# A change to a kernel

A Trainium2 kernel in raw Bass. Each change is traced through the code before it is run; then its result is given, and at the end why.

## The inputs

From the reference program:

~~~python
kernel_name = 'mk_decoder_postln_d1_seqx_r4_ecc4c3'
~~~

The reference program's inputs, by name, type and shape:

~~~text
x: float32 [32, 256, 256]
ctx_1024: float32 [32, 120, 256]
fside_1xSxS2_0: float32 [1, 256, 120]
L0_attn_Wq: float32 [256, 256]
L0_attn_Wk: float32 [16, 256]
L0_attn_Wv: float32 [16, 256]
L0_xattn_W1: float32 [256, 256]
L0_xattn_b1: float32 [256]
L0_xattn_W2: float32 [256, 256]
L0_xattn_b2: float32 [256]
L0_ffn_Wg: float32 [8, 256]
L0_ffn_W1: float32 [8, 1024, 256]
L0_ffn_b1: float32 [8, 1024]
L0_ffn_Wo: float32 [256, 512]
L0_ffn_bo: float32 [256]
~~~

## The kernel

This version passes the check below. Parts that the changes do not touch are left out, as marked.

~~~python
from contextlib import ExitStack
import numpy as np
import concourse.bass as bass
from concourse import mybir
F32 = mybir.dt.float32
BF16 = mybir.dt.bfloat16
F32R = mybir.dt.float32r
U32 = mybir.dt.uint32
ALU = mybir.AluOpType
ACT = mybir.ActivationFunctionType
AX = mybir.AxisListType
P = 128
EPS = 1e-5
# ... lines 14 to 17 left out
class Step:
    def __init__(self, j, r):
        self.j, self.r = j, r
    def back(self, k):
        return Step(self.j, self.r - k)
    @property
    def fixed(self):
        return isinstance(self.j, int)
    @property
    def n(self):
        return 4 * self.j + self.r
    @property
    def half(self):
        return 2 * self.j + self.r // 2
    @property
    def s2(self):
        return self.r % 2
    @property
    def s4(self):
        return self.r % 4
def attention(nc, ctx, io, dram):
    B, S, D = io["x"].shape
# ... lines 40 to 43 left out
    QC = S // P
    E = io["wg_t"].shape[1]
# ... lines 46 to 48 left out
    GROUP = 4 * SC
    NGROUP = B // 4
    STRIDE = dram["stride"]
    def sb(name, shape, dt=F32):
        return ctx.enter_context(nc.sbuf_tensor(name, shape, dt))
    def ps(name, shape, dt=F32):
        return ctx.enter_context(nc.psum_tensor(name, shape, dt))
    def sem(name):
        return ctx.enter_context(nc.semaphore(name))
    qstack = sb("qstack", [P, 4, NH, S], BF16)
    with (nc.sbuf_tensor("w1", [P, DC, D], F32) as w1, nc.sbuf_tensor("w2t", [P, DC, D], F32) as w2t,
          nc.sbuf_tensor("wc", [P, DC, D], F32) as wc, nc.sbuf_tensor("gram", [P, DC, D], F32) as gram,
          nc.sbuf_tensor("ctx_t", [P, DC, 2, GROUP], F32) as ctx_t):
# ... lines 62 to 69 left out
    ident = sb("ident", [P, P])
    ident_b = sb("ident_b", [P, P], BF16)
    neg_half = sb("neg_half", [P, QC])
    neg_one = sb("neg_one", [P, QC])
    eps_c = sb("eps_c", [P, QC])
# ... lines 75 to 111 left out
    csum = sb("csum", [P, 2, QC])
    crec = sb("crec", [P, 2, QC])
    cprob_t = sb("cprob_t", [SC, 2, S])
# ... lines 115 to 117 left out
    mv2 = sb("mv2", [P, 2, QC, 2])
    vare2 = sb("vare2", [P, 2, QC])
# ... lines 120 to 126 stand in the diff
    top = sb("top", [P, 2, QC, 8])
    topi = sb("topi", [P, 2, QC, 8], U32)
    topf = sb("topf", [P, 2, QC, 2])
    gneg = sb("gneg", [P, 2, QC])
    gexp = sb("gexp", [P, 2, QC, E])
# ... lines 132 to 136 left out
    before = sb("before", [P, P], BF16)
# ... lines 138 to 142 left out
    base = dram["base"]
# ... lines 144 to 163 left out
    sm = {n: sem(n) for n in names}
    def wait(eng, name, value):
        if isinstance(value, int) and value <= 0:
            return
        eng.wait_ge(sm[name], value)
    def done(b, per=1, k=None):
        k = per if k is None else k
        return per * b.n + k
    def active(b):
        return not b.fixed or 0 <= b.n < B
    def clamp(b):
        return Step(0, B - 1) if b.fixed and b.n >= B else b
    def pipeline(eng, step):
        for r in range(8):
            step(Step(0, r))
        with eng.Fori(2, B // 4) as j:
            for r in range(4):
                step(Step(j, r))
        for r in range(7):
            step(Step(B // 4, r))
# ... lines 184 to 191 left out
    block = ctx.enter_context(nc.Block())
    @block.sync
    def _(sp):
# ... lines 195 to 197 left out
        for k in range(KROWS // DK):
            sp.dma_start(wk[:, :, k * DK:(k + 1) * DK],
                         io["wk_t"].rearrange("(c p) o -> p c o", p=P)).then_inc(sm["projections_loaded"], 16)
# ... lines 201 to 210 left out
        def load_experts(t):
            H2 = dram["b1"].shape[1] // E
            if t.n == B + 1:
                sp.dma_start(dram["bo"][:, :], io["bo"].unsqueeze(0).to_broadcast([P, D])
                             ).then_inc(dram["biases_loaded"], 16)
                for e in range(E):
                    sp.dma_start(dram["b1"][:, e * H2:(e + 1) * H2], io["f1_b"][e].unsqueeze(0).to_broadcast([P, H2])
                                 ).then_inc(dram["biases_loaded"], 16)
            if t.n == B + 3:
                wait(sp, "pv_done", 4 * B)
                wait(sp, "exp_done", UNITS * B)
                for e in range(E):
                    sp.dma_start(dram["w1_raw"][:, :, e * H2:(e + 1) * H2],
                                 io["f1_t"][e].rearrange("(c p) h -> p c h", p=P)
                                 ).then_inc(dram["w1_loaded"][e], 16)
        def load_xt(b):
            if active(b):
                wait(sp, "kv_projected", done(b.back(2)))
                sp.dma_start(xt[:, b.s2], io["x_t"][bass.ds(b.n, 1)].rearrange("o (c p) s -> p (o c) s", p=P)
                             ).then_inc(sm[f"xt_loaded{b.s2}"], 16)
        def step(t):
# ... lines 232 to 242 stand in the diff
                wait(sp, "y1_ready", done(b.back(2)))
                sp.dma_start(xres[:, b.s2], io["x"][bass.ds(b.n, 1)].rearrange("o (c p) d -> p (o c) d", p=P)
                             ).then_inc(sm[f"xres_loaded{b.s2}"], 16)
            b = t.back(4)
            if active(b):
                wait(sp, "cross_out", done(b.back(2)))
                sp.dma_start(ctxv[:, b.s2], io["context"][bass.ds(b.n, 1)].rearrange("o k d -> (o k) d")
                             ).then_inc(sm[f"ctxv_loaded{b.s2}"], 16)
            b = t.back(2)
            if active(b):
                wait(sp, "m_copied", done(b))
                sp.dma_start(qstack[KROWS:KROWS + MROWS, b.s4], mrows[:, b.s2]).then_inc(sm[f"m_stacked{b.s2}"], 16)
            b = t
            if active(b):
                wait(sp, "q1_cast", done(b))
                wait(sp, "q_split", done(b, 2))
                sp.dma_start(dram["q"][b.s2].rearrange("t (c p) s -> p t c s", p=P), qpart[:, b.s2]
                             ).then_inc(sm["q_stored"], 16)
                wait(sp, "q_stored", done(b, 16))
                wait(sp, "scored", done(b.back(4), UNITS))
                for i, part in enumerate(QPART):
                    sp.dma_start(qstack[i * DK:(i + 1) * DK, b.s4],
                                 dram["q"][b.s2, part].rearrange("(h d) s -> d h s", d=DK)
                                 ).then_inc(sm[f"q_stacked{b.s2}"], 16)
            if t.fixed:
                load_experts(t)
        pipeline(sp, step)
        for s in range(2):
            sp.wait_ge(sm[f"x2_stored{s}"], 16 * (B // 2))
    @block.gpsimd
    def _(pool):
        pool.memset(ident[:, :], 0.0).then_inc(sm["pool_chain"], 1)
        pool.memset(neg_half[:, :], -0.5)
        pool.memset(neg_one[:, :], -1.0)
        pool.memset(eps_c[:, :], EPS)
        pool.memset(all_ones[:, :], 1.0)
        pool.memset(before[:, :], 1.0)
# ... lines 280 to 286 stand in the diff
        pool.iota(iota_e[:, :, :], pattern=[[0, QC], [1, E]], base=0, channel_multiplier=0,
                  allow_small_or_imprecise_dtypes=True)
# ... lines 289 to 291 left out
        pool.affine_select(out=ident[:, :], in_=ident[:, :], compare_op=ALU.not_equal, fill=1.0, base=0,
                           pattern=[[-1, P]], channel_multiplier=1).then_inc(sm["pool_chain"], 1)
        pool.wait_ge(sm["pool_chain"], 3)
        pool.affine_select(out=before[:, :], in_=before[:, :], compare_op=ALU.is_gt, fill=0.0, base=0,
                           pattern=[[1, P]], channel_multiplier=-1)
        pool.tensor_copy(ident_b[:, :], ident[:, :]).then_inc(sm["consts_made"], 1)
        def rstd(b, var, mv, vare, nmean, out, shift, ready):
            wait(pool, var, done(b))
            pool.tensor_tensor(vare[:, b.s2], mv[:, b.s2, :, 1], eps_c[:, :], ALU.add)
            pool.tensor_tensor(nmean[:, b.s2], mv[:, b.s2, :, 0], neg_one[:, :], ALU.mult).then_inc(sm[ready], 1)
            wait(pool, ready, 3 * b.n + 1)
            pool.tensor_tensor(out[:, b.s2], vare[:, b.s2], neg_half[:, :], ALU.pow).then_inc(sm[ready], 1)
            wait(pool, ready, 3 * b.n + 2)
            pool.tensor_tensor(shift[:, b.s2], nmean[:, b.s2], out[:, b.s2], ALU.mult).then_inc(sm[ready], 1)
        def step(t):
            b7, b6, b4 = t.back(7), t.back(6), t.back(4)
            if active(b6):
                rstd(b6, "var2_ready", mv2, vare2, nmean2, rstd2, shift2, "rstd2_ready")
            if active(t):
                wait(pool, "q_rest", done(t))
                wait(pool, "q_stored", done(t.back(2), 16))
                pool.tensor_tensor(qpart[:, t.s2, 1], qrest[:, t.s2], one_c[:, :].unsqueeze(2).to_broadcast([P, DC, S]),
                                   ALU.mult).then_inc(sm["q_split"], 1)
                wait(pool, "slots_ready", done(b7))
                wait(pool, "q_split", 2 * t.n + 1)
                pool.tensor_tensor(qpart[:, t.s2, 2], qrest[:, t.s2], qpart[:, t.s2, 1], ALU.subtract
                                   ).then_inc(sm["q_split"], 1)
            if active(b7):
                if not active(t):
                    wait(pool, "slots_ready", done(b7))
                for c in range(QC):
                    for k in range(2):
                        pool.indirect_dma_start(
                            out=dram["lists"], out_offset=bass.IndirectOffsetOnAxis(
                                ap=slots[:, b7.s2, 2 * c + k:2 * c + k + 1], axis=0),
                            in_=x2[:, b7.s2, c, :], in_offset=None).then_inc(sm[f"dispatched{b7.s2}"], 16)
            if active(b4):
                wait(pool, "att_normed", done(b4, 2))
                wait(pool, f"xres_loaded{b4.s2}", 16 * b4.half + 16)
                pool.tensor_tensor(y1[:, b4.s2], att[:, b4.s2], xres[:, b4.s2], ALU.add).then_inc(sm["y1_ready"], 1)
                rstd(b4, "var1_ready", mv1, vare1, nmean1, rstd1, shift1, "rstd1_ready")
# ... lines 333 to 336 left out
    def _(pe):
# ... lines 338 to 409 left out
        def step(t):
            b1, b2, b3, b4, b5, b6 = (t.back(k) for k in range(1, 7))
# ... lines 412 to 530 left out
    def _(act):
        copy = nc.scalar.copy
# ... lines 533 to 560 left out
        def step(t):
            b2, b3, b4, b5, b6 = (t.back(k) for k in range(2, 7))
            for u in range(UNITS):
# ... lines 564 to 592 left out
                if u == 7 and active(b5):
# ... lines 594 to 596 left out
                    for c in range(QC):
                        last = nc.scalar.activation(cprob[:, b5.s2, c, :], cscore[:, b5.s2, c, :], ACT.Exp,
                                                    bias=cnegmax[:, b5.s2, c:c + 1],
# ... lines 600 to 605 left out
                if u == 11 and active(b6):
                    wait(act, "gate_max", done(b6))
                    wait(act, "comb_ready", done(b6.back(2)))
                    for c in range(QC):
                        nc.scalar.activation(gexp[:, b6.s2, c, :], logits[:, b6.s2, c, :], ACT.Exp,
                                             bias=gneg[:, b6.s2, c:c + 1], accum_out=gsum[:, b6.s2, c:c + 1])
                        last = nc.scalar.activation(gtop[:, b6.s2, c, :], top[:, b6.s2, c, 0:2], ACT.Exp,
                                                    bias=gneg[:, b6.s2, c:c + 1])
# ... lines 614 to 638 left out
    def _(dve):
# ... lines 640 to 654 left out
        def stats(y, out, b, name):
# ... lines 656 to 689 left out
        def step(t):
            b1, b2, b4, b5, b6, b7 = (t.back(k) for k in (1, 2, 4, 5, 6, 7))
            gate = lambda k: dve.wait_ge(sm["gate_link"], done(b6, 7, k))
            for u in range(UNITS):
# ... lines 694 to 785 left out
                if u == 12 and active(b6):
                    wait(dve, "gate_exp", done(b6))
                    v.scalar_tensor_tensor(gden[:, b6.s2], gsum[:, b6.s2], GATE_EPS, gtop[:, b6.s2, :, 0], ALU.mult,
                                           ALU.add).then_inc(sm["gate_link"], 1)
# ... lines 790 to 799 left out
                if u == 13 and active(b5):
                    wait(dve, "cross_exp", done(b5))
                    v.reciprocal(crec[:, b5.s2], csum[:, b5.s2]).then_inc(sm["crec_ready"], 1)
# ... lines 803 to 805 left out
                if u == 14 and active(b5):
                    wait(dve, "crec_ready", done(b5))
                    wait(dve, "cross_out", done(b5))
                    for c in range(QC):
                        last = v.scalar_tensor_tensor(y2[:, b5.s2, c, :], psA[:, c * D:(c + 1) * D],
                                                      crec[:, b5.s2, c:c + 1], x1[:, b5.s2, c, :], ALU.mult, ALU.add)
                    last.then_inc(sm["y2_ready"], 1)
            if t.fixed and t.n == 0:
                copy_vectors()
            for g in context_group(t, UNITS):
                copy_keybias(g)
            if active(b6):
# ... lines 818 to 828 stand in the diff
                now, then = base[:, b6.s2, :], base[:, 1 - b6.s2, :]
                v.tensor_tensor(place[:, b6.s2], count[:, 0:QC, :], now.unsqueeze(1).to_broadcast([P, QC, E]), ALU.add)
                v.tensor_tensor(then, count[:, QC, :], now, ALU.add).then_inc(sm["slot_link"], 1)
# ... lines 832 to 852 stand in the diff
    wo_lo = sb("wo_lo", [P, HC, D], F32R)
    cnt = sb("cnt", [P, E])
# ... lines 855 to 859 left out
    number = sb("number", [P, TILES])
    past = sb("past", [P, TILES])
    rowf = sb("rowf", [P, TILES])
    expf = sb("expf", [P, TILES])
    row_tab = sb("row_tab", [P, TILES], I32)
    exp_tab = sb("exp_tab", [P, TILES], I32)
    pad_place = sb("pad_place", [P, E])
    pad_rows = sb("pad_rows", [P, E], U32)
    pad = sb("pad", [P, ROW])
    partition = sb("partition", [P, 1])
    with nc.sbuf_tensor("wo_raw", [P, HC, D], F32) as wo_raw:
# ... lines 871 to 897 stand in the diff
            return
# ... lines 899 to 914 stand in the diff
        eng.wait_ge(sm["w1_rounded"], e + 1)
# ... lines 916 to 933 stand in the diff
        pool.memset(pad[:, :], 0.0).then_inc(sm["consts_made2"], 1)
        pool.iota(partition[:, :], pattern=[[0, 1]], base=0, channel_multiplier=1, allow_small_or_imprecise_dtypes=True)
# ... lines 936 to 949 stand in the diff
                ap=pad_rows[:, e:e + 1], axis=0), in_=pad[:, :], in_offset=None).then_inc(sm["pads_written"], 16)
# ... lines 951 to 972 stand in the diff
        pe.wait_ge(sm["consts_made2"], 2)
        pe.wait_ge(sm["tables_ready"], 2)
# ... lines 975 to 977 left out
        def product(out, hi, lo, w_hi, w_lo, chunks, columns, lo_ready):
            for k in range(chunks):
                part = slice(k * P, (k + 1) * P)
                mm(out, hi[:, part], w_hi[:, k, columns], start=k == 0, stop=False)
                mm(out, hi[:, part], w_lo[:, k, columns], start=False, stop=False)
            lo_ready()
            for k in range(chunks):
                last = mm(out, lo[:, k * P:(k + 1) * P], w_hi[:, k, columns], start=False, stop=k == chunks - 1)
            return last
        def load_expert(i):
            return pe.value_load(exp_tab[0:1, bass.ds(i.n, 1)], min_val=0, max_val=E - 1)
        ahead = []
        def step(t):
# ... lines 991 to 1028 stand in the diff
        act.wait_ge(sm["wo_loaded"], 16)
        copy(wo_hi[:, :, :], wo_raw[:, :, :]).then_inc(sm["wo_rounded"], 1)
        for e in range(E):
# ... lines 1032 to 1053 stand in the diff
        links = 0
        def link(ins):
            nonlocal links
# ... lines 1057 to 1059 left out
        dve.wait_ge(sm["consts_made2"], 2)
        last = base[:, 0, :]
        link(v.tensor_scalar(pad_place[:, :], last, partition[:, :], None, ALU.add))
        v.tensor_copy(pad_rows[:, :], pad_place[:, :]).then_inc(sm["pad_rows_ready"], 1)
# ... lines 1064 to 1068 left out
        for e in range(1, E):
            link(v.tensor_tensor(upto[:, e:e + 1], upto[:, e - 1:e], ntile[:, e:e + 1], ALU.add))
        link(v.tensor_scalar(skip[:, :], ntile[:, :], -float(P), float(STRIDE), ALU.mult, ALU.add))
        link(v.tensor_scalar(rowf[:, :], number[:, :], float(P), None, ALU.mult))
        link(v.memset(expf[:, :], 0.0))
        for e in range(E):
            link(v.tensor_scalar(past[:, :], number[:, :], upto[:, e:e + 1], None, ALU.is_ge))
            link(v.scalar_tensor_tensor(rowf[:, :], past[:, :], skip[:, e:e + 1], rowf[:, :], ALU.mult, ALU.add))
            link(v.tensor_tensor(expf[:, :], expf[:, :], past[:, :], ALU.add))
        v.tensor_scalar(row_tab[:, :], rowf[:, :], float(E * STRIDE), None, ALU.min).then_inc(sm["tables_ready"], 1)
        v.tensor_scalar(exp_tab[:, :], expf[:, :], float(E - 1), None, ALU.min).then_inc(sm["tables_ready"], 1)
        dve.wait_ge(sm["tables_ready"], 2)
        dve.wait_ge(sm["wo_rounded"], 1)
        v.tensor_tensor(wo_lo[:, :, :], wo_raw[:, :, :], wo_hi[:, :, :].bitcast(F32), ALU.subtract
                        ).then_inc(sm["wo_split"], 1)
        for e in range(E):
            if e not in POOL_SPLITS:
                split_w1(v, dve, e, "w1_split")
        dve.wait_ge(sm["w1_split"], E - len(POOL_SPLITS))
# ... lines 1088 to 1224 stand in the diff
    H2 = io["f1_b"].shape[1]
    T = B * S
    stride = T + P
# ... lines 1228 to 1235 stand in the diff
            "biases_loaded": ctx.enter_context(nc.semaphore("biases_loaded")),
            "w1_loaded": [ctx.enter_context(nc.semaphore(f"w1_loaded{e}")) for e in range(E)],
            "stride": stride,
            "out": out,
# ... lines 1240 to 1246 stand in the diff
    from concourse import bacc
    from concourse.bass_utils import run_bass_kernel_spmd
    a = {k: np.asarray(v) for k, v in inputs.items()}
    D = a["x"].shape[2]
# ... lines 1251 to 1270 left out
    arrays, io = {}, {}
    for name, array in laid.items():
        array = np.ascontiguousarray(array)
        arrays[f"in_{name}"] = array
        io[name] = nc.dram_tensor(f"in_{name}", array.shape, mybir.dt.from_np(array.dtype), kind="ExternalInput").ap()
    out = nc.dram_tensor("out", a["x"].shape, F32, kind="ExternalOutput").ap()
    decoder_layer(nc, io, out)
    result = run_bass_kernel_spmd(nc, [arrays], core_ids=[0])
    return result.results[0]["out"]
~~~

## The check

Each version is built for the chip and then run in the instruction-level simulator with its race detector on. The run must end, and the outputs must be finite and agree with the reference within bounds. A version can fail by a data race, a semaphore race, a deadlock, NaN or inf, wrong values, a read of memory that it has not written, or a refusal by the build. The simulator fills memory that was never written with NaN and refuses most reads of bytes that still belong to an earlier tile.

## Change 1, to the kernel above

~~~diff
--- before.py
+++ after.py
@@ -120,7 +120,7 @@
     nmean2 = sb("nmean2", [P, 2, QC])
     rstd2 = sb("rstd2", [P, 2, QC])
     shift2 = sb("shift2", [P, 2, QC])
-    ROW = D + E + 1
+    ROW = D + E + 2
     x2 = sb("x2", [P, 2, QC, ROW])
     x2t = sb("x2t", [P, 2, DC, S])
     logits = sb("logits", [P, 2, QC, E])
@@ -232,11 +232,11 @@
             load_xt(t)
             if t.fixed and t.n == 0:
                 load_setup()
-            b = t.back(6)
+            b = t.back(7)
             if active(b):
-                wait(sp, "x2_ready", done(b))
-                rows = dram["sum"][0:B * S, :].rearrange("(b s) d -> b s d", s=S)[bass.ds(b.n, 1)]
-                sp.dma_start(rows.rearrange("o (c p) d -> p (o c) d", p=P), x2[:, b.s2, :, 0:D]
+                wait(sp, "comb_ready", done(b))
+                rows = dram["sum"].rearrange("(b s) d -> b s d", s=S)[bass.ds(b.n, 1)]
+                sp.dma_start(rows.rearrange("o (c p) d -> p (o c) d", p=P), x2[:, b.s2, :, 0:D + E]
                              ).then_inc(sm[f"x2_stored{b.s2}"], 16)
             b = t.back(3)
             if active(b):
@@ -280,7 +280,7 @@
         pool.iota(base[:, 0, :], pattern=[[STRIDE, E]], base=0, channel_multiplier=0,
                   allow_small_or_imprecise_dtypes=True)
         for s in range(2):
-            pool.iota(x2[:, s, :, D + E], pattern=[[P, QC]], base=s * S, channel_multiplier=1,
+            pool.iota(x2[:, s, :, D + E], pattern=[[2 * P, QC]], base=2 * s * S, channel_multiplier=2,
                       allow_small_or_imprecise_dtypes=True)
         pool.memset(one_c[:, :], 1.0)
         pool.memset(ones_row[:, :], 1.0)
@@ -818,11 +818,11 @@
                 gate(7)
                 wait(dve, "hot_ready", done(b6))
                 for c in range(QC):
-                    last = v.scalar_tensor_tensor(x2[:, b6.s2, c, D:D + E], gexp[:, b6.s2, c, :],
+                    v.scalar_tensor_tensor(x2[:, b6.s2, c, D:D + E], gexp[:, b6.s2, c, :],
                                                   gden[:, b6.s2, c:c + 1], hotsum[:, b6.s2, c, :], ALU.mult, ALU.mult)
-                last.then_inc(sm["comb_ready"], 1)
+                v.tensor_copy(x2[:, b6.s2, :, D + E + 1], topf[:, b6.s2, :, 0]).then_inc(sm["comb_ready"], 1)
                 if not b6.fixed or b6.n >= 2:
-                    v.tensor_scalar(x2[:, b6.s2, :, D + E], x2[:, b6.s2, :, D + E], float(2 * S), None, ALU.add)
+                    v.tensor_scalar(x2[:, b6.s2, :, D + E], x2[:, b6.s2, :, D + E], float(4 * S), None, ALU.add)
                 wait(dve, "counted", done(b6))
                 wait(dve, "slot_link", 3 * b6.n - 2)
                 count = psB[:, 0:3 * E].rearrange("p (c e) -> p c e", e=E)
@@ -832,21 +832,29 @@
         pipeline(dve, step)
 def experts(nc, ctx, io, dram):
     base = dram["base"]
-    T, D = dram["sum"].shape
-    T -= P
+    T = dram["sum"].shape[0]
+    D = io["x"].shape[2]
     E, _, H2 = io["f1_t"].shape
     H = H2 // 2
     DC, HC = D // P, H // P
-    ROW = D + E + 1
+    ROW = dram["lists"].shape[1]
+    ID, FIRST = D + E, D + E + 1
     STRIDE = dram["stride"]
     TILES = 2 * T // P + E
+    QC = 2
+    PAIRS = T // (QC * P)
     def sb(name, shape, dt=F32):
         return ctx.enter_context(nc.sbuf_tensor(name, shape, dt))
     def ps(name, shape, dt=F32):
         return ctx.enter_context(nc.psum_tensor(name, shape, dt))
     I32 = mybir.dt.int32
+    with (nc.sbuf_tensor("rows", [P, 4, QC, 2 * H], F32) as rows, nc.sbuf_tensor("row_sum", [P, 4, H], F32) as row_sum,
+          nc.sbuf_tensor("x2in", [P, 4, QC, D + E], F32) as x2in, nc.sbuf_tensor("y", [P, 4, QC, D], F32) as y):
+        pass
     w1_lo = sb("w1_lo", [P, DC, E * H2], F32R)
     ident = sb("ident2", [P, P])
+    with nc.sbuf_tensor("result", [P, 4, QC, D], F32) as result:
+        pass
     w1_hi = sb("w1_hi", [P, DC, E * H2], F32R)
     w1_raw, b1, bo = dram["w1_raw"], dram["b1"], dram["bo"]
     wo_hi = sb("wo_hi", [P, HC, D], F32R)
@@ -871,27 +879,40 @@
         pass
     xe = sb("xe", [P, 4, ROW])
     hb = sb("hb", [P, 2, H])
-    g = sb("g", [P, 2, H])
+    g = sb("g", [P, 4, H])
     sig = sb("sig", [P, 2, H])
-    yb = sb("yb", [P, 2, D])
-    y = sb("y", [P, 2, D])
     xet_hi = sb("xet_hi", [P, 2, DC * P], F32R)
     xet_lo = sb("xet_lo", [P, 2, DC * P], F32R)
     gt_hi = sb("gt_hi", [P, 2, HC * P], F32R)
     gt_lo = sb("gt_lo", [P, 2, HC * P], F32R)
-    weight = sb("weight", [P, 4, 1])
-    token = sb("token", [P, 4], U32)
-    psX = ps("psX", [P, 512])
-    psG = ps("psG", [P, 512])
+    away = sb("away", [P, 4])
+    slot = sb("slot", [P, 4], U32)
+    csum = sb("csum2", [P, 2, QC])
+    stats = sb("stats3", [P, 4, QC, 6])
+    mv = sb("mv3", [P, 4, QC, 2])
+    vare = sb("vare3", [P, 4, QC])
+    rstd = sb("rstd3", [P, 4, QC])
+    nmean = sb("nmean3", [P, 4, QC])
+    shift = sb("shift3", [P, 4, QC])
+    neg_one = sb("neg_one3", [P, QC])
+    eps_c = sb("eps3", [P, QC])
+    neg_half = sb("neg_half3", [P, QC])
+    psX = ps("psX", [P, 2, 512])
     psHa = ps("psHa", [P, 2, 512])
     psHb = ps("psHb", [P, 2, 512])
-    psY = ps("psY", [P, 2, 512])
+    psG = psHa
+    psY = psHb
     names = ["wo_loaded", "w1_split_pool", "consts_made2", "pads_written", "table_link", "tables_ready", "pad_rows_ready",
              "xe_loaded0", "xe_loaded1", "xe_loaded2", "xe_loaded3",
-             "x_transposed", "b_product", "a_product", "g_transposed", "y_product",
+             "x_transposed", "b_product", "a_product",
              "w1_rounded", "w1_split", "wo_rounded", "wo_split",
-             "xet_rounded", "xet_split", "sig_ready", "gt_rounded", "gt_split",
-             "hb_ready", "ha_ready", "g_ready", "yb_ready", "y_ready", "token_ready", "summed"]
+             "xet_rounded", "xet_split", "sig_ready", "away_ready",
+             "hb_ready", "ha_ready", "g_ready", "g_stored0", "g_stored1", "g_stored2", "g_stored3",
+             "rows_loaded0", "rows_loaded1", "rows_loaded2", "rows_loaded3",
+             "x2_loaded0", "x2_loaded1", "x2_loaded2", "x2_loaded3",
+             "rows_added", "g_transposed", "gt_rounded", "gt_split", "y_product", "csum_ready", "x2_biased", "y_ready",
+             "stats3_ready", "var3_ready", "rstd3_ready", "normed",
+             "result_stored0", "result_stored1", "result_stored2", "result_stored3"]
     sm = {n: ctx.enter_context(nc.semaphore(n)) for n in names}
     def wait(eng, name, value):
         if isinstance(value, int) and value <= 0:
@@ -899,16 +920,26 @@
         eng.wait_ge(sm[name], value)
     def done(i, per=1):
         return per * (i.n + 1)
-    def active(i):
-        return not i.fixed or 0 <= i.n < TILES
+    def ring(i):
+        return 16 * (i.j + i.r // 4)
+    def active(i, count=TILES):
+        return not i.fixed or 0 <= i.n < count
     def pipeline(eng, step):
         for r in range(8):
             step(Step(0, r))
         with eng.Fori(2, TILES // 4) as j:
             for r in range(4):
                 step(Step(j, r))
+        for r in range(3):
+            step(Step(TILES // 4, r))
+    def pair_pipeline(eng, step):
+        for r in range(8):
+            step(Step(0, r))
+        with eng.Fori(2, PAIRS // 4) as j:
+            for r in range(4):
+                step(Step(j, r))
         for r in range(4):
-            step(Step(TILES // 4, r))
+            step(Step(PAIRS // 4, r))
     POOL_SPLITS = (1, 4, 6)
     def split_w1(ops, eng, e, name):
         part = slice(e * H2, (e + 1) * H2)
@@ -916,18 +947,40 @@
         ops.tensor_tensor(w1_lo[:, :, part], w1_raw[:, :, part], w1_hi[:, :, part].bitcast(F32), ALU.subtract
                           ).then_inc(sm[name], 1)
     block = ctx.enter_context(nc.Block())
+    stored_rows = dram["g_rows"][0:2 * T, :].rearrange("(b p c k) h -> b p c (k h)", p=P, c=QC, k=2)
+    x2_rows = dram["sum"].rearrange("(b p c) d -> b p c d", p=P, c=QC)
+    out = dram["out"].rearrange("b s d -> (b s) d").rearrange("(b p c) d -> b p c d", p=P, c=QC)
     @block.sync
     def _(sp):
         sp.dma_start(wo_raw[:, :, :], io["wo_t"].rearrange("(c p) d -> p c d", p=P)).then_inc(sm["wo_loaded"], 16)
         sp.wait_ge(sm["wo_split"], 1)
         sp.wait_ge(sm["tables_ready"], 2)
-        sp.wait_ge(sm["pads_written"], 16 * (E + 2))
+        sp.wait_ge(sm["pads_written"], 16 * (E + 1))
         def step(t):
             if active(t):
-                wait(sp, "y_ready", done(t.back(4)))
+                wait(sp, "g_ready", done(t.back(4)))
                 row = sp.value_load(row_tab[0:1, bass.ds(t.n, 1)], min_val=0, max_val=E * STRIDE)
                 sp.dma_start(xe[:, t.s4], dram["lists"][bass.ds(row, P), :]).then_inc(sm[f"xe_loaded{t.s4}"], 16)
         pipeline(sp, step)
+        sp.wait_ge(sm["a_product"], TILES)
+        def load_x2(t):
+            wait(sp, "y_ready", done(t.back(4), QC))
+            sp.dma_start(x2in[:, t.s4], x2_rows[bass.ds(t.n, 1)].rearrange("o p c d -> (o p) c d")
+                         ).then_inc(sm[f"x2_loaded{t.s4}"], 16)
+        def load_rows(t):
+            wait(sp, "rows_added", done(t.back(4), QC))
+            sp.dma_start(rows[:, t.s4], stored_rows[bass.ds(t.n, 1)].rearrange("o p c h -> (o p) c h")
+                         ).then_inc(sm[f"rows_loaded{t.s4}"], 16)
+        for n in range(4):
+            load_x2(Step(0, n))
+        for s in range(4):
+            sp.wait_ge(sm[f"g_stored{s}"], 16 * (TILES // 4))
+        def pair_step(t):
+            if active(t, PAIRS):
+                load_rows(t)
+                if not t.fixed or t.n >= 4:
+                    load_x2(t)
+        pair_pipeline(sp, pair_step)
     @block.gpsimd
     def _(pool):
         pool.memset(ident[:, :], 0.0)
@@ -936,14 +989,16 @@
         pool.iota(listbase[:, :], pattern=[[STRIDE, E]], base=0, channel_multiplier=0,
                   allow_small_or_imprecise_dtypes=True)
         pool.iota(number[:, :], pattern=[[1, TILES]], base=0, channel_multiplier=0, allow_small_or_imprecise_dtypes=True)
+        pool.memset(eps_c[:, :], EPS)
+        pool.memset(neg_one[:, :], -1.0)
+        pool.memset(neg_half[:, :], -0.5)
         pool.wait_ge(sm["consts_made2"], 1)
         pool.affine_select(out=ident[:, :], in_=ident[:, :], compare_op=ALU.not_equal, fill=1.0, base=0,
                            pattern=[[-1, P]], channel_multiplier=1)
-        pool.iota(pad[:, ROW - 1:ROW], pattern=[[0, 1]], base=T, channel_multiplier=1,
+        pool.iota(pad[:, ID:ID + 1], pattern=[[0, 1]], base=2 * T, channel_multiplier=2,
                   allow_small_or_imprecise_dtypes=True).then_inc(sm["consts_made2"], 1)
         pool.wait_ge(sm["consts_made2"], 2)
         pool.dma_start(dram["lists"][E * STRIDE:E * STRIDE + P, :], pad[:, :]).then_inc(sm["pads_written"], 16)
-        pool.dma_start(dram["sum"][T:T + P, :], pad[:, 0:D]).then_inc(sm["pads_written"], 16)
         pool.wait_ge(sm["pad_rows_ready"], 1)
         for e in range(E):
             pool.indirect_dma_start(out=dram["lists"], out_offset=bass.IndirectOffsetOnAxis(
@@ -951,22 +1006,39 @@
         for e in POOL_SPLITS:
             split_w1(pool, pool, e, "w1_split_pool")
         def step(t):
-            i, o = t.back(2), t.back(3)
-            if active(i):
-                wait(pool, "y_ready", done(o))
-                wait(pool, "summed", 16 * o.n)
-                wait(pool, "yb_ready", done(i))
-                pool.tensor_tensor(y[:, i.s2], yb[:, i.s2], weight[:, i.s4].to_broadcast([P, D]), ALU.mult
-                                   ).then_inc(sm["y_ready"], 1)
+            o = t.back(2)
+            if active(t):
+                wait(pool, f"xe_loaded{t.s4}", ring(t) + 16)
+                wait(pool, "g_ready", done(o))
+                pool.tensor_tensor(away[:, t.s4:t.s4 + 1], xe[:, t.s4, FIRST:FIRST + 1],
+                                   expf[:, bass.ds(t.n, 1)], ALU.subtract).then_inc(sm["away_ready"], 1)
             if active(o):
-                if o.fixed and not active(i):
-                    wait(pool, "y_ready", done(o))
-                    wait(pool, "summed", 16 * o.n)
-                pool.indirect_dma_start(out=dram["sum"], out_offset=bass.IndirectOffsetOnAxis(
-                    ap=token[:, o.s4:o.s4 + 1], axis=0), in_=y[:, o.s2], in_offset=None, compute_op=ALU.add
-                    ).then_inc(sm["summed"], 16)
+                if not active(t):
+                    wait(pool, "g_ready", done(o))
+                pool.indirect_dma_start(out=dram["g_rows"], out_offset=bass.IndirectOffsetOnAxis(
+                    ap=slot[:, o.s4:o.s4 + 1], axis=0), in_=g[:, o.s4], in_offset=None
+                    ).then_inc(sm[f"g_stored{o.s4}"], 16)
         pipeline(pool, step)
-        pool.wait_ge(sm["summed"], 16 * TILES)
+        def pair_step(t):
+            if active(t, PAIRS):
+                wait(pool, f"rows_loaded{t.s4}", ring(t) + 16)
+                for c in range(QC):
+                    wait(pool, "g_transposed", QC * t.n + c - 3)
+                    pool.tensor_tensor(row_sum[:, t.s2 * QC + c], rows[:, t.s4, c, 0:H], rows[:, t.s4, c, H:2 * H], ALU.add
+                                       ).then_inc(sm["rows_added"], 1)
+            b = t.back(3)
+            if active(b, PAIRS):
+                wait(pool, "var3_ready", done(b))
+                wait(pool, "normed", done(b.back(4)))
+                pool.tensor_tensor(vare[:, b.s4], mv[:, b.s4, :, 1], eps_c[:, :], ALU.add)
+                pool.tensor_tensor(nmean[:, b.s4], mv[:, b.s4, :, 0], neg_one[:, :], ALU.mult
+                                   ).then_inc(sm["rstd3_ready"], 1)
+                wait(pool, "rstd3_ready", 3 * b.n + 1)
+                pool.tensor_tensor(rstd[:, b.s4], vare[:, b.s4], neg_half[:, :], ALU.pow).then_inc(sm["rstd3_ready"], 1)
+                wait(pool, "rstd3_ready", 3 * b.n + 2)
+                pool.tensor_tensor(shift[:, b.s4], nmean[:, b.s4], rstd[:, b.s4], ALU.mult
+                                   ).then_inc(sm["rstd3_ready"], 1)
+        pair_pipeline(pool, pair_step)
     @block.tensor
     def _(pe):
         mm = nc.tensor.matmul
@@ -991,38 +1063,44 @@
             i = t.back(1)
             if active(i):
                 e = ahead.pop() if ahead else load_expert(i)
-            i = t
-            if active(i):
-                wait(pe, f"xe_loaded{i.s4}", 16 * (i.j + i.r // 4) + 16)
-                wait(pe, "xet_split", done(i.back(1)))
+            if active(t):
+                wait(pe, f"xe_loaded{t.s4}", ring(t) + 16)
+                wait(pe, "xet_split", done(t.back(2)))
                 for k in range(DC):
-                    last = nc.tensor.transpose(psX[:, k * P:(k + 1) * P], xe[:, i.s4, k * P:(k + 1) * P], ident[:, :])
+                    last = nc.tensor.transpose(psX[:, t.s2, k * P:(k + 1) * P], xe[:, t.s4, k * P:(k + 1) * P],
+                                               ident[:, :])
                 last.then_inc(sm["x_transposed"], 1)
-            i = t.back(1)
             if active(i):
                 wait(pe, "xet_rounded", done(i))
                 wait(pe, "hb_ready", done(i.back(2)))
                 product(psHb[:, i.s2, :], xet_hi[:, i.s2], xet_lo[:, i.s2], w1_hi, w1_lo, DC, bass.ds(e * H2 + H, H),
                         lambda: wait(pe, "xet_split", done(i))).then_inc(sm["b_product"], 1)
-            o = t.back(2)
-            if active(o):
-                wait(pe, "g_ready", done(o))
-                wait(pe, "gt_split", done(o.back(1)))
-                for k in range(HC):
-                    last = nc.tensor.transpose(psG[:, k * P:(k + 1) * P], g[:, o.s2, k * P:(k + 1) * P], ident[:, :])
-                last.then_inc(sm["g_transposed"], 1)
-            if active(i):
                 wait(pe, "ha_ready", done(i.back(2)))
                 product(psHa[:, i.s2, :], xet_hi[:, i.s2], xet_lo[:, i.s2], w1_hi, w1_lo, DC, bass.ds(e * H2, H),
                         lambda: None).then_inc(sm["a_product"], 1)
             if active(i) and active(t) and t.r % 4 != 3:
                 ahead.append(load_expert(t))
-            if active(o):
-                wait(pe, "gt_rounded", done(o))
-                wait(pe, "yb_ready", done(o.back(2)))
-                product(psY[:, o.s2, 0:D], gt_hi[:, o.s2], gt_lo[:, o.s2], wo_hi, wo_lo, HC, slice(0, D),
-                        lambda: wait(pe, "gt_split", done(o))).then_inc(sm["y_product"], 1)
         pipeline(pe, step)
+        def combine(m, s, c):
+            wait(pe, "gt_rounded", m + 1)
+            wait(pe, "y_ready", m - 1)
+            product(psY[:, c, 0:D], gt_hi[:, c], gt_lo[:, c], wo_hi, wo_lo, HC, slice(0, D),
+                    lambda: wait(pe, "gt_split", m + 1)).then_inc(sm["y_product"], 1)
+        def pair_step(t):
+            b = t.back(1)
+            for c in range(QC):
+                if active(t, PAIRS):
+                    wait(pe, "rows_added", QC * t.n + c + 1)
+                    wait(pe, "gt_split", QC * t.n + c - 1)
+                    for k in range(HC):
+                        last = nc.tensor.transpose(psG[:, c, k * P:(k + 1) * P],
+                                                   row_sum[:, t.s2 * QC + c, k * P:(k + 1) * P], ident[:, :])
+                    last.then_inc(sm["g_transposed"], 1)
+                if c == 0 and active(b, PAIRS):
+                    combine(QC * t.n - 1, b, 1)
+                if c == 1 and active(t, PAIRS):
+                    combine(QC * t.n, t, 0)
+        pair_pipeline(pe, pair_step)
     @block.scalar
     def _(act):
         copy = nc.scalar.copy
@@ -1032,22 +1110,36 @@
             act.wait_ge(dram["w1_loaded"][e], 16)
             copy(w1_hi[:, :, e * H2:(e + 1) * H2], w1_raw[:, :, e * H2:(e + 1) * H2]).then_inc(sm["w1_rounded"], 1)
         def step(t):
-            i = t
-            if active(i):
-                wait(act, "x_transposed", done(i))
-                wait(act, "a_product", done(i.back(2)))
-                copy(xet_hi[:, i.s2], psX[:, 0:D]).then_inc(sm["xet_rounded"], 1)
-            o = t.back(2)
-            if active(o):
-                wait(act, "g_transposed", done(o))
-                wait(act, "y_product", done(o.back(2)))
-                copy(gt_hi[:, o.s2], psG[:, :]).then_inc(sm["gt_rounded"], 1)
+            if active(t):
+                wait(act, "x_transposed", done(t))
+                wait(act, "a_product", done(t.back(2)))
+                copy(xet_hi[:, t.s2], psX[:, t.s2, 0:D]).then_inc(sm["xet_rounded"], 1)
             i = t.back(1)
             if active(i):
                 wait(act, "hb_ready", done(i))
                 wait(act, "g_ready", done(i.back(2)))
                 nc.scalar.activation(sig[:, i.s2], hb[:, i.s2], ACT.Sigmoid).then_inc(sm["sig_ready"], 1)
         pipeline(act, step)
+        def pair_step(t):
+            for c in range(QC):
+                if active(t, PAIRS):
+                    wait(act, "g_transposed", QC * t.n + c + 1)
+                    wait(act, "y_product", QC * t.n + c - 1)
+                    copy(gt_hi[:, c], psG[:, c]).then_inc(sm["gt_rounded"], 1)
+            b = t.back(3)
+            if active(b, PAIRS):
+                wait(act, "rstd3_ready", 3 * b.n + 3)
+                wait(act, f"result_stored{b.s4}", ring(b))
+                for c in range(QC):
+                    last = nc.scalar.activation(result[:, b.s4, c, :], y[:, b.s4, c, :], ACT.Identity,
+                                                scale=rstd[:, b.s4, c:c + 1], bias=shift[:, b.s4, c:c + 1])
+                last.then_inc(sm["normed"], 1)
+                wait(act, "normed", done(b))
+                act.dma_start(out[bass.ds(b.n, 1)].rearrange("o p c d -> (o p) c d"), result[:, b.s4]
+                              ).then_inc(sm[f"result_stored{b.s4}"], 16)
+        pair_pipeline(act, pair_step)
+        for s in range(4):
+            act.wait_ge(sm[f"result_stored{s}"], 16 * (PAIRS // 4))
     @block.vector
     def _(dve):
         v = nc.vector
@@ -1088,137 +1180,68 @@
         dve.wait_ge(sm["wo_split"], 1)
         dve.wait_ge(dram["biases_loaded"], 16 * (1 + E))
         def step(t):
-            x, i, o = t, t.back(1), t.back(2)
+            x, i = t, t.back(1)
             if active(x):
                 wait(dve, "xet_rounded", done(x))
-                v.tensor_tensor(xet_lo[:, x.s2], psX[:, 0:D], xet_hi[:, x.s2].bitcast(F32), ALU.subtract
+                v.tensor_tensor(xet_lo[:, x.s2], psX[:, x.s2, 0:D], xet_hi[:, x.s2].bitcast(F32), ALU.subtract
                                 ).then_inc(sm["xet_split"], 1)
             if active(i):
                 e = dve.value_load(exp_tab[0:1, bass.ds(i.n, 1)], min_val=0, max_val=E - 1)
-                wait(dve, f"xe_loaded{i.s4}", 16 * (i.j + i.r // 4) + 16)
-                wait(dve, "summed", 16 * (i.n - 3))
                 wait(dve, "b_product", done(i))
                 wait(dve, "sig_ready", done(i.back(2)))
                 v.tensor_tensor(hb[:, i.s2], psHb[:, i.s2, :], b1[:, bass.ds(e * H2 + H, H)], ALU.add
                                 ).then_inc(sm["hb_ready"], 1)
-                v.tensor_copy(token[:, i.s4:i.s4 + 1], xe[:, i.s4, ROW - 1:ROW])
-                v.tensor_copy(weight[:, i.s4], xe[:, i.s4, bass.ds(e + D, 1)]).then_inc(sm["token_ready"], 1)
-            if active(o):
-                wait(dve, "gt_rounded", done(o))
-                v.tensor_tensor(gt_lo[:, o.s2], psG[:, :], gt_hi[:, o.s2].bitcast(F32), ALU.subtract
-                                ).then_inc(sm["gt_split"], 1)
-            if active(i):
+                wait(dve, "away_ready", done(i))
+                wait(dve, f"g_stored{i.s4}", ring(i))
+                v.scalar_tensor_tensor(slot[:, i.s4:i.s4 + 1], away[:, i.s4:i.s4 + 1], 0.0, xe[:, i.s4, ID:ID + 1],
+                                       ALU.not_equal, ALU.add)
                 wait(dve, "a_product", done(i))
-                wait(dve, "g_transposed", done(i.back(2)))
-                v.tensor_tensor(g[:, i.s2], psHa[:, i.s2, :], b1[:, bass.ds(e * H2, H)], ALU.add
+                v.tensor_tensor(g[:, i.s4], psHa[:, i.s2, :], b1[:, bass.ds(e * H2, H)], ALU.add
                                 ).then_inc(sm["ha_ready"], 1)
                 wait(dve, "ha_ready", done(i))
                 wait(dve, "sig_ready", done(i))
-                v.tensor_tensor(g[:, i.s2], g[:, i.s2], sig[:, i.s2], ALU.mult).then_inc(sm["g_ready"], 1)
-            if active(o):
-                wait(dve, "y_product", done(o))
-                wait(dve, "y_ready", done(o.back(2)))
-                v.tensor_tensor(yb[:, o.s2], psY[:, o.s2, 0:D], bo[:, :], ALU.add).then_inc(sm["yb_ready"], 1)
+                v.scalar_tensor_tensor(g[:, i.s4], g[:, i.s4], xe[:, i.s4, bass.ds(e + D, 1)], sig[:, i.s2], ALU.mult,
+                                       ALU.mult).then_inc(sm["g_ready"], 1)
         pipeline(dve, step)
-def final_norm(nc, ctx, io, dram):
-    T, D = dram["sum"].shape
-    T -= P
-    QC = 4
-    B = T // (P * QC)
-    def sb(name, shape, dt=F32):
-        return ctx.enter_context(nc.sbuf_tensor(name, shape, dt))
-    total = sb("total", [P, 4, QC, D])
-    stats = sb("stats3", [P, 4, QC, 6])
-    mv = sb("mv3", [P, 4, QC, 2])
-    vare = sb("vare3", [P, 4, QC])
-    rstd = sb("rstd3", [P, 4, QC])
-    nmean = sb("nmean3", [P, 4, QC])
-    shift = sb("shift3", [P, 4, QC])
-    neg_one = sb("neg_one3", [P, QC])
-    eps_c = sb("eps3", [P, QC])
-    neg_half = sb("neg_half3", [P, QC])
-    result = sb("result", [P, 4, QC, D])
-    names = ["consts_made3", "stats3_ready", "var3_ready", "rstd3_ready", "normed"]
-    names += [f"total_loaded{s}" for s in range(4)] + [f"result_stored{s}" for s in range(4)]
-    sm = {n: ctx.enter_context(nc.semaphore(n)) for n in names}
-    def wait(eng, name, value):
-        if isinstance(value, int) and value <= 0:
-            return
-        eng.wait_ge(sm[name], value)
-    def active(b):
-        return not b.fixed or 0 <= b.n < B
-    def pipeline(eng, step):
-        for r in range(8):
-            step(Step(0, r))
-        with eng.Fori(2, B // 4) as j:
-            for r in range(4):
-                step(Step(j, r))
-        for r in range(3):
-            step(Step(B // 4, r))
-    block = ctx.enter_context(nc.Block())
-    rows = dram["sum"][0:T, :].rearrange("(b p c) d -> b p c d", p=P, c=QC)
-    out = dram["out"].rearrange("b s d -> (b s) d").rearrange("(b p c) d -> b p c d", p=P, c=QC)
-    @block.sync
-    def _(sp):
-        def step(t):
-            if active(t):
-                wait(sp, "normed", t.n - 3)
-                sp.dma_start(total[:, t.s4], rows[bass.ds(t.n, 1)].rearrange("o p c d -> (o p) c d")
-                             ).then_inc(sm[f"total_loaded{t.s4}"], 16)
-        pipeline(sp, step)
-    @block.scalar
-    def _(act):
-        def step(t):
-            b = t.back(3)
-            if active(b):
-                wait(act, "rstd3_ready", 3 * b.n + 3)
-                wait(act, f"result_stored{b.s4}", 16 * (b.j + b.r // 4))
+        def split_rows(t, c):
+            wait(dve, "gt_rounded", QC * t.n + c + 1)
+            v.tensor_tensor(gt_lo[:, c], psG[:, c], gt_hi[:, c].bitcast(F32), ALU.subtract
+                            ).then_inc(sm["gt_split"], 1)
+        def finish(b, c):
+            wait(dve, "y_product", QC * b.n + c + 1)
+            if c == 0:
+                wait(dve, "normed", done(b.back(4)))
+                wait(dve, "x2_biased", done(b))
+            v.tensor_tensor(y[:, b.s4, c, :], psY[:, c, 0:D], x2in[:, b.s4, c, 0:D], ALU.add).then_inc(sm["y_ready"], 1)
+        def pair_step(t):
+            b, q = t.back(1), t.back(2)
+            if active(t, PAIRS):
+                wait(dve, f"x2_loaded{t.s4}", ring(t) + 16)
+                v.tensor_reduce(csum[:, t.s2], x2in[:, t.s4, :, D:D + E], AX.X, ALU.add).then_inc(sm["csum_ready"], 1)
+                split_rows(t, 0)
+            if active(b, PAIRS):
+                finish(b, 1)
+            if active(q, PAIRS):
+                wait(dve, "stats3_ready", done(q))
+            if active(t, PAIRS):
+                wait(dve, "csum_ready", done(t))
                 for c in range(QC):
-                    last = nc.scalar.activation(result[:, b.s4, c, :], total[:, b.s4, c, :], ACT.Identity,
-                                                scale=rstd[:, b.s4, c:c + 1], bias=shift[:, b.s4, c:c + 1])
-                last.then_inc(sm["normed"], 1)
-                wait(act, "normed", b.n + 1)
-                act.dma_start(out[bass.ds(b.n, 1)].rearrange("o p c d -> (o p) c d"), result[:, b.s4]
-                              ).then_inc(sm[f"result_stored{b.s4}"], 16)
-        pipeline(act, step)
-        for s in range(4):
-            act.wait_ge(sm[f"result_stored{s}"], 16 * (B // 4))
-    @block.gpsimd
-    def _(pool):
-        pool.memset(eps_c[:, :], EPS)
-        pool.memset(neg_one[:, :], -1.0)
-        pool.memset(neg_half[:, :], -0.5).then_inc(sm["consts_made3"], 1)
-        pool.wait_ge(sm["consts_made3"], 1)
-        def step(t):
-            b = t.back(2)
-            if active(b):
-                wait(pool, "var3_ready", b.n + 1)
-                pool.tensor_tensor(vare[:, b.s4], mv[:, b.s4, :, 1], eps_c[:, :], ALU.add)
-                pool.tensor_tensor(nmean[:, b.s4], mv[:, b.s4, :, 0], neg_one[:, :], ALU.mult
-                                   ).then_inc(sm["rstd3_ready"], 1)
-                wait(pool, "rstd3_ready", 3 * b.n + 1)
-                pool.tensor_tensor(rstd[:, b.s4], vare[:, b.s4], neg_half[:, :], ALU.pow).then_inc(sm["rstd3_ready"], 1)
-                wait(pool, "rstd3_ready", 3 * b.n + 2)
-                pool.tensor_tensor(shift[:, b.s4], nmean[:, b.s4], rstd[:, b.s4], ALU.mult
-                                   ).then_inc(sm["rstd3_ready"], 1)
-        pipeline(pool, step)
-    @block.vector
-    def _(dve):
-        v = nc.vector
-        def step(t):
-            b = t.back(1)
-            if active(b):
-                wait(dve, "stats3_ready", b.n + 1)
-            if active(t):
-                wait(dve, f"total_loaded{t.s4}", 16 * (t.j + t.r // 4) + 16)
+                    last = v.scalar_tensor_tensor(x2in[:, t.s4, c, 0:D], bo[:, :], csum[:, t.s2, c:c + 1],
+                                                  x2in[:, t.s4, c, 0:D], ALU.mult, ALU.add)
+                last.then_inc(sm["x2_biased"], 1)
+            if active(q, PAIRS):
                 for c in range(QC):
-                    last = v.bn_stats(stats[:, t.s4, c, :], total[:, t.s4, c, :])
+                    last = v.bn_aggr(mv[:, q.s4, c, :], stats[:, q.s4, c, :])
+                last.then_inc(sm["var3_ready"], 1)
+            if active(b, PAIRS):
+                wait(dve, "y_ready", QC * b.n + QC)
+                for c in range(QC):
+                    last = v.bn_stats(stats[:, b.s4, c, :], y[:, b.s4, c, :])
                 last.then_inc(sm["stats3_ready"], 1)
-            if active(b):
-                for c in range(QC):
-                    last = v.bn_aggr(mv[:, b.s4, c, :], stats[:, b.s4, c, :])
-                last.then_inc(sm["var3_ready"], 1)
-        pipeline(dve, step)
+            if active(t, PAIRS):
+                split_rows(t, 1)
+                finish(t, 0)
+        pair_pipeline(dve, pair_step)
 def decoder_layer(nc, io, out):
     B, S, D = io["x"].shape
     E = io["wg_t"].shape[1]
@@ -1228,8 +1251,9 @@
     with ExitStack() as ctx:
         dram = {
             "q": nc.dram_tensor("q_parts", (2, 3, D, S), BF16, kind="Internal").ap(),
-            "sum": nc.dram_tensor("sums", (T + P, D), F32, kind="Internal").ap(),
-            "lists": nc.dram_tensor("lists", (E * stride + P, D + E + 1), F32, kind="Internal").ap(),
+            "sum": nc.dram_tensor("sums", (T, D + E), F32, kind="Internal").ap(),
+            "g_rows": nc.dram_tensor("g_rows", (2 * (T + P), H2 // 2), F32, kind="Internal").ap(),
+            "lists": nc.dram_tensor("lists", (E * stride + P, D + E + 2), F32, kind="Internal").ap(),
             "base": ctx.enter_context(nc.sbuf_tensor("base", [P, 2, E], F32)),
             "b1": ctx.enter_context(nc.sbuf_tensor("f_b1", [P, E * H2], F32)),
             "bo": ctx.enter_context(nc.sbuf_tensor("f_bo", [P, D], F32)),
@@ -1240,7 +1264,7 @@
         }
         with nc.sbuf_tensor("w1_raw", [P, D // P, E * H2], F32) as w1_raw:
             dram["w1_raw"] = w1_raw
-        for phase in (attention, experts, final_norm):
+        for phase in (attention, experts):
             with ExitStack() as own:
                 phase(nc, own, io, dram)
 def kernel(**inputs):
~~~

### Trace

1. Hunks in order.
   - `ROW` grows by one column; `x2` and `lists` widen.
   - SP stores `x2[..., 0:D + E]` at `t.back(7)`, after `comb_ready`, into a `sum` tensor of T rows.
   - The id iota doubles, so id = 2·token.
   - DVE copies `topf[..., 0]` into column D+E+1 and that copy carries `comb_ready`. The id step becomes 4S.
   - `experts` gains overlaid buffers (`rows`, `row_sum`, `x2in`, `y`, `result`), four `g` slots and two-bank `psX`; `psG`/`psY` become `psHa`/`psHb`. Semaphores and a pair pipeline are new.
   - Pool computes `away` and scatters `g` without accumulation into `g_rows`.
   - PE, ACT and DVE lose the output half of the tile loop and gain `pair_step`. `final_norm` goes.

2. Does the store at lag 7 finish for every batch? The tail is `range(7)`, t = B..B+6, so b reaches B-1. DVE raises `comb_ready` for b at its step b+6; SP asks at step b+7. SP's earlier waits, such as `kv_projected` for b+5, belong to older work. The lines that reuse `x2` are left out. The final 16·(B//2) per `x2_stored` still matches.
   The id add touches column D+E, outside 0:D+E, so it does not meet the store.
   Who writes column D+E+1 before dispatch? The `tensor_copy` precedes the slot work on the same DVE queue, and dispatch waits on `slots_ready`. The writer of `topf` is left out; `gate(7)` stands before its use.

3. Ids: base 2sS, steps 2P per c and 2 per partition give 2(sS+128c+p); two batches later +4S is right. `stored_rows` reads "(b p c k) h", so row 2·token+k. `slot = (away != 0) + ID`: k=0 for the first expert's tile, 1 otherwise. Each token stands in two lists, so rows 0..2T-1 are all written. Pads carry 2T+2p; the largest row is 2T+255 in 2(T+128).

4. Overlays. `copy(gt_hi, psG)` fixes H=512 and `POOL_SPLITS` reaches 6. With E=8 (top-8 width) and D=256, `w1_lo` holds 2·8·1024·4 = 65536 bytes. `rows` 32768 + `row_sum` 8192 + `x2in` 4·2·264·4 = 8448 + `y` 8192 = 57600. That stays inside `w1_lo` and clear of `ident`. D=128 would break this, while D=384 would make the two weight copies nearly fill SBUF.
   SP waits `a_product` ≥ TILES before any `x2in` load, and that is PE's last weight read. `rows` come later still, `row_sum` after `rows_loaded`, `y` after `y_product`, and `result` (over `w1_hi`) after `rstd3_ready`. All are ordered after the weights' use.
   `wo_raw` is 4096 bytes; `xe`, laid there, is 4·266·4 = 4256, so only `xe` covers it and its load waits `wo_split`.

5. Space: `g` gains 4096 bytes, `yb` and `y` give back 4096, and statistics and small columns add about 450. The total cannot be formed, since the left-out tables are unknown. PSUM falls from 8 banks to 6.

6. Tile loop, tile 0: SP loads; PE transposes into `psX[:,0]`; ACT rounds; DVE splits. At t=1 PE makes b, DVE makes `hb`, Pool's `away` 0 is already made, ACT makes `sig`, DVE writes `slot` and `g`. At Pool step 2 `g_ready` ≥ 1 holds and the scatter leaves.
   Tile 4: DVE waits `g_stored0` ≥ 16 before rewriting `slot[0]` and `g[0]`; Pool issued that at step 2. SP's `xe[0]` reload waits `g_ready` 1, after all readers.
   `away[0]` for tile 4 waits `g_ready` 3, past its DVE reader. Does DVE read `xe` without its removed `xe_loaded` wait? `away_ready` follows Pool's wait on it. `expf` is complete before `tables_ready`, which SP awaited before any load.
   The last tile is TILES-1: computed at t=TILES, scattered at TILES+1; the tail covers TILES..TILES+2.

7. Two-bank `psX`: PE at t waits `xet_split` t-1, meaning tile t-2 was read by both engines. `psHa` and `psHb` keep `ha_ready` and `hb_ready` at i-2. No bank is shared.

8. Is the scatter ordered against itself? The removed `summed` waits serialized tiles. Real rows are unique, but pad ids 2T+2p repeat in every partly filled tile, and trailing tiles have `expf` = E, so all name 2T+2p+1. Tiles n and n+1 can be in flight together; only n-4 is awaited. The Trainium skill says two DMAs through one engine are unordered in their writes.
   These rows hold g·0, and `stored_rows` stops at 2T, so values are unaffected. The overlap is formally an unordered write pair in DRAM. Whether the detector resolves index-driven rows is not shown. The passing dispatch keeps several scatters into `lists` in flight, so the whole tensor is not counted as one region, yet those rows are disjoint. This stays open as a risk.

9. Pair loop with m = 2n+c. PE transposes m after `rows_added` m+1 and `gt_split` m-1, so `psG[c]` from m-2 has been read. ACT rounds after `y_product` m-1; `combine` waits `gt_rounded` m+1 and `y_ready` m-1. DVE raises `y_ready` in m order: `finish(b,1)` is 2n-1, then `finish(t,0)` is 2n.
   Step n=1: PE transposes 2, combines 1 (`gt_split` 2 from DVE step 0), transposes 3, combines 2. DVE: split 2, finish 1, bias, stats of 0, split 3, finish 2. ACT copies 2 once `y_product` 1 (combine 0) holds, and 3 after combine 1. No cycle.
   Step 4: `finish(4,0)` waits `normed` 1; ACT norms pair 0 at step 3; Pool's rstd for it is also step 3; `var3_ready` came at DVE step 2. It closes.
   Tail: ACT's b = PAIRS-1 falls at PAIRS+2, within the four tail steps.

10. Reuse: `rows` by `rows_added` 2(n-3); `x2in` by `y_ready` 2(n-3), after both finishes; `row_sum` by `g_transposed` m-3; `result` by `ring(b)`. `mv` at DVE step t belonged to pair t-6; the wait `normed` ≥ t-4 at step t-1 covers it. Phase 2's first PE write to `psHa` follows `rows_added`, hence every `g_stored`, hence every `g_ready`.
    Same-engine reads have `csum_ready`, `x2_biased`, `y_ready` and `stats3_ready`.

11. Arithmetic: Σ w·g·Wo + (Σw)·bo + x2 equals the former accumulated sum. Operands: `xe[..., ds(e + D, 1)]` is a [P,1] pointer scalar and one PSUM input is used per DVE instruction. Pool touches SBUF only.

12. Weighing: counts, slots, banks and overlays close. The one open place is step 8's pad rows, harmless in value but unordered; it is only a possible detector report. The riskiest new access otherwise is `x2in` over `w1_lo`, closed by `sp.wait_ge(sm["a_product"], TILES)`. A pass is forecast, with a data race on `g_rows` as the alternative.

Verdict before the run: it passes the check (chance of passing: 66 in 100).

### Result

The version failed with a data race.

~~~text
RaceCondition: Single-core race (core 0)
WRITE(g_rows) without proper synchronization with prior op WRITE(g_rows) that updates g_stored3 to 528, but this WRITE only waited on g_stored3 >= 512. Both are SDMA packets (numbered per (queue, engine) ring, over the whole run, in the order their producers registered them): prior is packet #268 on SWDGE queue 0 (qPoolDynamic) engine 6; current is packet #269 on SWDGE queue 0 (qPoolDynamic) engine 0: different SDMA engines of one queue, and nothing but a waited semaphore orders packets across engines. Remedy: wait the earlier DMA's semaphore before issuing the later one, or keep every packet  [cut]
Prior Instruction I-7575 :  PL DMACopy out=[dt.float32@g_rows_set:[[512, 16640], [1, 512]]] in=[dt.float32@g_set+1536:[[2048, 128], [1, 512]], dt.uint32@slot_set+3:[[4, 128], [1, 1]], R[Pool_last_index_7573]] queue=qPoolDynamic mode=Copy oob_is_err=True cce_op=AluOpType.bypass single_packet=False ant_dge_precooked=False  update:S[g_stored3]+=16
Current Instruction I-7587 :  PL DMACopy out=[dt.float32@g_rows_set:[[512, 16640], [1, 512]]] in=[dt.float32@g_set:[[2048, 128], [1, 512]], dt.uint32@slot_set:[[4, 128], [1, 1]], R[Pool_last_index_7585]] queue=qPoolDynamic mode=Copy oob_is_err=True cce_op=AluOpType.bypass single_packet=False ant_dge_precooked=False  update:S[g_stored0]+=16
~~~

## Trying a fix

Step 8 found this. The earlier write lifts `g_stored3` to 528 (tile 131); the later one signals `g_stored0` (tile 132) and had waited only for 512 (tile 127). They use engines 6 and 0. Each scatter must wait for its predecessor's full count. The remedy text is cut.

~~~diff
--- before.py
+++ after.py
@@ -1016,4 +1016,6 @@
                 if not active(t):
                     wait(pool, "g_ready", done(o))
+                p = o.back(1)
+                wait(pool, f"g_stored{p.s4}", ring(p) + 16)
                 pool.indirect_dma_start(out=dram["g_rows"], out_offset=bass.IndirectOffsetOnAxis(
                     ap=slot[:, o.s4:o.s4 + 1], axis=0), in_=g[:, o.s4], in_offset=None
~~~

Tile 132 now waits for `g_stored3` at 528, and the chain orders every earlier scatter too. For tile 0 the value is 0 and is skipped. The next increment of each waited semaphore comes from a later scatter of the same queue, so no count can run ahead, and the awaited DMA is already issued, so no cycle arises. No space is added. The remaining risk is a hidden fault in the pair phase or in the values. Chance of passing: 85 in 100.

The patched version passed the check.

The run confirms that waiting for each predecessor removes the race, and no second fault appeared; the patched version was not run on a chip. The wait cures the race but adds more order than needed: it also holds back scatters whose rows are disjoint, so overlap between scatters is given up. "Each scatter must wait for its predecessor's full count" is too strong, since pad rows distinct within the four-tile window would also do.

## Why change 1 failed

Scatters that name equal rows need a waited completion or an explicit GpSimd drain between them, since one queue does not order their writes. The equal rows come from the pads: one `pad` block serves every list end and the block at `E * STRIDE`, to which the `ALU.min` of `row_tab` clamps all trailing tiles. Likely the racing pair is the last expert's partly filled tile and the first trailing one.

Before the change, `wait(pool, "summed", 16 * o.n)`, whose twin under `if o.fixed and not active(i)` served the last tile, made each scatter wait for all earlier ones. The change left only `wait(dve, f"g_stored{i.s4}", ring(i))`, four tiles back.

On a chip (not run) nothing is harmed: `stored_rows` reads only `[0:2 * T, :]`, so either order leaves the output alone.

The trace in hindsight. Step 8 found the pair: trailing tiles "all name 2T+2p+1" and "only n-4 is awaited". It then let the matter rest on "values are unaffected" and "Whether the detector resolves index-driven rows is not shown". The check fails a version on a data race whatever the values, so unread rows were no excuse. The step's own remark that the dispatch keeps several scatters into `lists` in flight already spoke against whole-tensor tracking; rows judged one by one would flag equal rows.

Step 12 therefore ranked a followed fault as merely possible. Step 8's statements about the rows and the window hold; it could have added that partly filled tiles at least four tiles apart are ordered by the `g_stored` semaphores, and that expert 0's pads take the even row 2T+2p.

To carry over. When a change drops the wait that serialized indirect scatters, list the rows named by padding and trailing tiles within the remaining in-flight window; equal rows are a race for this checker even if nobody reads them.
